# A change to a kernel

A Trainium2 kernel in raw Bass. Each change is traced through the code before it is run; then its result is given, and at the end why.

## The inputs

From the reference program:

~~~python
kernel_name = 'mk_gnn_ffn_d2_gnn_r32_bdd3d2'
~~~

The reference program's inputs, by name, type and shape:

~~~text
x: float32 [256, 512]
src: int32 [8192]
dst: int32 [8192]
L0_gnn_weight: float32 [512, 512]
L0_gnn_bias: float32 [512]
L0_ffn_g_w: float32 [64, 512]
L0_ffn_gate_bias: float32 [64]
L0_ffn_w1: float32 [66, 512, 64]
L0_ffn_w2: float32 [66, 64, 512]
L0_ffn_w3: float32 [66, 512, 64]
L1_gnn_W_l: float32 [512, 512]
L1_gnn_W_r: float32 [512, 512]
L1_gnn_b: float32 [512]
L1_ffn_ln_scale: float32 [512]
L1_ffn_ln_bias: float32 [512]
L1_ffn_shared_in_w: float32 [2048, 512]
L1_ffn_shared_out_w: float32 [512, 1024]
L1_ffn_shared_out_b: float32 [512]
L1_ffn_expert_in_w: float32 [2048, 512]
L1_ffn_expert_out_weight: float32 [8, 512, 1024]
L1_ffn_expert_out_bias: float32 [8, 512]
L1_ffn_group_gate_w: float32 [2, 512]
L1_ffn_expert_gate_w: float32 [8, 512]
L1_ffn_group_bias: float32 [2]
L1_ffn_expert_bias: float32 [8]
~~~

## The kernel

This version passes the check below. Parts that the changes do not touch are left out, as marked.

~~~python
from contextlib import ExitStack
import concourse.bass as bass
from concourse import mybir
F32 = mybir.dt.float32
F32R = mybir.dt.float32r
BF16 = mybir.dt.bfloat16
I32 = mybir.dt.int32
U32 = mybir.dt.uint32
ALU = mybir.AluOpType
ACT = mybir.ActivationFunctionType
AX = mybir.AxisListType
P = 128
TOKENS, FEATURES, EDGES = 256, 512, 8192
TILES = TOKENS // P
CHUNKS = FEATURES // P
EDGE_COLS = EDGES // P
LN_EPS = 1e-5
EXPERTS, TOP_K, PAIRS, ROUTED_PAIRS = 64, 6, 33, 32
UNITS, HIDDEN_CHUNKS, EXPERTS1, GROUPS = 16, 8, 8, 2
GATES1 = EXPERTS1 + GROUPS
SLOTS = 4
SLAB_W = 2048
PAIR_W = 1536
UNIT_W = 1024
GCN_SLAB = 0
PAIR_SLAB = 1
SAGE_R_SLAB = PAIR_SLAB + PAIRS
SAGE_L_SLAB = SAGE_R_SLAB + 1
IN_SLAB = SAGE_L_SLAB + 1
IN_SLABS = UNITS // 2
OUT_SLAB = IN_SLAB + IN_SLABS
OUT_SLABS = 2 + 2 * EXPERTS1
SLABS = OUT_SLAB + OUT_SLABS
HOT_COLS, HOT_BUFS = 4, 4
HOT_GROUPS = EDGE_COLS // HOT_COLS
HOT_ROUNDS = HOT_GROUPS // HOT_BUFS
LOOP_FIRST, LOOP_ROUNDS = 2, 7
LOOP_END = LOOP_FIRST + LOOP_ROUNDS * SLOTS
BIG = 1e30
def slab_width(s):
    return PAIR_W if PAIR_SLAB <= s < SAGE_R_SLAB else SLAB_W
def used_value(s):
    return s + 1 if s < IN_SLAB else s + 1 - IN_SLABS
def build(nc, x_in, src_in, dst_in, gcn_w_in, gcn_b_in, pairs_in, gates_in, gate_bias_in,
          sage_r_in, sage_l_in, sage_b_in, ln_scale_in, ln_bias_in, units_in, outs_in, out_bias_in,
          gate1_bias_in, out):
    with ExitStack() as ctx:
        def sb(name, shape, dt=F32):
            return ctx.enter_context(nc.sbuf_tensor(name, shape, dt))
        def sem(name):
            return ctx.enter_context(nc.semaphore(name))
        raw = [sb(f"raw{i}", [P, SLAB_W]) for i in range(SLOTS)]
# ... lines 53 to 58 left out
        sage_b = sb("sage_b", [P, FEATURES])
        gate_bias = sb("gate_bias", [P, EXPERTS])
        gate1_bias = sb("gate1_bias", [P, GATES1])
        out_bias = sb("out_bias", [EXPERTS1 + 1, FEATURES])
        ident = sb("ident", [P, P])
        diag = sb("diag", [P, TILES, TOKENS])
        iota_i = sb("iota_i", [P, TOKENS], I32)
        iota_b = sb("iota_b", [P, TOKENS, HOT_COLS], BF16)
        iota_f = sb("iota_f", [P, EXPERTS])
        minus_half = sb("minus_half", [P, TILES])
        pair_sel_f = sb("pair_sel_f", [4, P])
# ... lines 70 to 72 left out
        hot_slots = range(2, SLOTS)
        hot = [raw[slot][:].bitcast(BF16).rearrange("p (b e n j) -> p b e n j", e=2, n=TOKENS, j=HOT_COLS)[:, b]
               for slot in hot_slots for b in range(HOT_BUFS // len(hot_slots))]
        count_t = sb("count_t", [P, TILES, TOKENS])
        both_ways = sb("both_ways", [P, TILES, TOKENS])
# ... lines 78 to 93 left out
        stats = sb("stats", [P, TILES, 6])
        mean_var = sb("mean_var", [P, TILES, 2])
        var_eps = sb("var_eps", [P, TILES])
        rstd = sb("rstd", [P, TILES])
        top = sb("top", [P, TILES, 8])
        top_i = sb("top_i", [P, TILES, 8], U32)
        top_f = sb("top_f", [P, TILES, 8])
        neg_max = sb("neg_max", [P, TILES])
        exp_sum = sb("exp_sum", [P, TILES])
        exp_rec = sb("exp_rec", [P, TILES])
        probs = sb("probs", [P, TILES, EXPERTS])
        picked = sb("picked", [P, TILES, EXPERTS])
        replaced = sb("replaced", [P, TILES, EXPERTS])
        not_top = sb("not_top", [P, TILES, EXPERTS])
        comb = sb("comb", [P, TILES, EXPERTS])
        comb_parts = sb("comb_parts", [P, TILES, 2, EXPERTS], F32R)
        combT = sb("combT", [P, TOKENS], F32R)
        logits1 = sb("logits1", [P, TILES, GATES1])
        group_on = sb("group_on", [P, TILES, GROUPS])
        group_pen = sb("group_pen", [P, TILES, GROUPS])
        e1 = sb("e1", [P, TILES, EXPERTS1])
        p1 = sb("p1", [P, TILES, EXPERTS1])
        hits1 = sb("hits1", [P, TILES, 2, EXPERTS1])
        count1 = sb("count1", [P, TILES, P])
        count1T = sb("count1T", [EXPERTS1 + 1, TOKENS])
        comb1 = sb("comb1", [P, TILES, EXPERTS1])
        silu = [sb(f"silu{i}", [P, TOKENS]) for i in range(2)]
        glu = [sb(f"glu{i}", [P, TOKENS]) for i in range(2)]
        g = [sb(f"g{i}", [P, TOKENS]) for i in range(2)]
        g_hi = [sb(f"g_hi{i}", [P, TOKENS], F32R) for i in range(2)]
        g_lo = [sb(f"g_lo{i}", [P, TOKENS], F32R) for i in range(2)]
        hid = sb("hid", [P, 2 * UNITS * TOKENS], F32R)
        hid_hi, hid_lo = hid[:, 0:UNITS * TOKENS], hid[:, UNITS * TOKENS:]
        comb_rows = hid[0:4, 0:ROUTED_PAIRS * TOKENS]
        bank = [ctx.enter_context(nc.psum_tensor(f"bank{i}", [P, 512], F32)) for i in range(8)]
        y = bank[0:2]
        gate_ps = bank[2:4]
        up_ps = bank[4:6]
        misc = bank[6:8]
        pair_banks = [(gate_ps[0], up_ps[0]), (gate_ps[1], up_ps[1]), (y[0], y[1]), (misc[0], misc[1])]
        edges_in, x_in_s, consts_in = sem("edges_in"), sem("x_in"), sem("consts_in")
        raw_in = [sem(f"raw_in{i}") for i in range(SLOTS)]
# ... lines 136 to 151 left out
        comb_ready, comb_hi_done, comb_lo_done = sem("comb_ready"), sem("comb_hi_done"), sem("comb_lo_done")
        combT_ps, combT_ready, rows_in = sem("combT_ps"), sem("combT_ready"), sem("rows_in")
        up_ready, silu_done, glu_done = sem("up_ready"), sem("silu_done"), sem("glu_done")
        spread, g_done, g_hi_done, g_lo_done = sem("spread"), sem("g_done"), sem("g_hi_done"), sem("g_lo_done")
# ... lines 156 to 164 left out
        def tile_of(a, t):
            return a[:, :, t * P:(t + 1) * P]
        def low_wait(eng, s):
            eng.wait_ge(lo_done, s)
        @block.sync
        def _(sp):
            def load(slot, source, width):
                sp.dma_start(raw[slot][:, 0:width], source).then_inc(raw_in[slot], 16)
            sp.dma_start(edges_i[:, 0, :], src_in.rearrange("(p j) -> p j", p=P)).then_inc(edges_in, 16)
            sp.dma_start(edges_i[:, 1, :], dst_in.rearrange("(p j) -> p j", p=P)).then_inc(edges_in, 16)
# ... lines 175 to 217 left out
        def _(pool):
            chain = [0]
            def link(ins):
                chain[0] += 1
                ins.then_inc(pool_chain, 1)
                pool.wait_ge(pool_chain, chain[0])
# ... lines 224 to 230 left out
            def inverse_roots(n):
                for t in range(TILES):
                    pool.wait_ge(var_ready, TILES * (n - 1) + t + 1)
                    nc.gpsimd.tensor_tensor(rstd[:, t:t + 1], var_eps[:, t:t + 1], minus_half[:, t:t + 1],
                                            ALU.pow).then_inc(rstd_ready, 1)
            inverse_roots(1)
            pool.wait_ge(hi_done, GCN_SLAB + 1)
            nc.gpsimd.tensor_tensor(w_lo[0][:], raw[0][:], w_hi[0][:].bitcast(F32), ALU.subtract).then_inc(gcn_lo_done, 1)
            nc.gpsimd.tensor_copy(iota_f[:], iota_i[:, 0:EXPERTS]).then_inc(pool_const, 1)
            link(nc.gpsimd.memset(diag[:], 0.0))
            nc.gpsimd.affine_select(out=diag[:], in_=diag[:], compare_op=ALU.not_equal, fill=1.0, base=0,
# ... lines 242 to 263 left out
        def _(act):
            act.dma_start(gcn_b[:], gcn_b_in.partition_broadcast(P)).then_inc(consts_in, 16)
            act.wait_ge(pad_done, 1)
            act.dma_start(gates[:, :, 0:EXPERTS + GATES1], gates_in).then_inc(consts_in, 16)
            act.dma_start(gate_bias[:], gate_bias_in.partition_broadcast(P)).then_inc(consts_in, 16)
            act.dma_start(sage_b[:], sage_b_in.partition_broadcast(P)).then_inc(consts_in, 16)
            act.dma_start(gate1_bias[:], gate1_bias_in.partition_broadcast(P)).then_inc(consts_in, 16)
            act.dma_start(out_bias[:], out_bias_in).then_inc(consts_in, 16)
            def high(s, slot, width, used=None):
                act.wait_ge(raw_in[slot], (s - slot) * (16 // SLOTS) + 16)
                if used is not None:
                    act.wait_ge(slab_used, used)
                nc.scalar.activation(w_hi[slot][:, 0:width], raw[slot][:, 0:width], ACT.Copy).then_inc(hi_done, 1)
            def split_transposed(n):
                for t in range(TILES):
                    act.wait_ge(transposed, TILES * n + t + 1)
                    nc.scalar.activation(tile_of(zT_hi, t), misc[t][:].rearrange("p (c n) -> p c n", c=CHUNKS),
                                         ACT.Copy).then_inc(zT_hi_done, 1)
            def copy_logits(n):
                act.wait_ge(logitsT_ready, n)
                nc.scalar.activation(logitsT[:], misc[1][:, 0:TOKENS], ACT.Copy).then_inc(logitsT_copied, 1)
            high(0, 0, SLAB_W)
            split_transposed(0)
            act.wait_ge(consts_in, 16 * 6)
            nc.scalar.activation(gates_hi[:], gates[:], ACT.Copy).then_inc(gates_hi_done, 1)
            high(PAIR_SLAB, PAIR_SLAB, PAIR_W)
            for t in range(TILES):
                act.wait_ge(hot_used, HOT_GROUPS)
                nc.scalar.activation(count_t[:, t, :], gate_ps[t][:, 0:TOKENS], ACT.Copy).then_inc(count_copied, 1)
            for t, ready in enumerate((u_ps_ready, slab_used)):
                act.wait_ge(ready, 1)
                act.wait_ge(dinv_ready, 1)
                nc.scalar.activation(u_hi[:, t, :], y[t][:], ACT.Copy, scale=dinv[:, t:t + 1]).then_inc(u_hi_done, 1)
            for s in range(PAIR_SLAB + 1, SLOTS):
                high(s, s, PAIR_W)
            split_transposed(1)
            copy_logits(1)
            def act_silu(k, q, source=None):
                act.wait_ge(up_ready, k + 1)
                nc.scalar.activation(silu[q][:], (source or gate_ps[q])[:, 0:TOKENS], ACT.Silu).then_inc(silu_done, 1)
            def act_g_high(k, q, dest=None):
                act.wait_ge(g_done, k + 1)
                nc.scalar.activation(g_hi[q][:] if dest is None else dest, g[q][:], ACT.Copy).then_inc(g_hi_done, 1)
            for t in range(TILES):
                act.wait_ge(max_ready, 1)
                nc.scalar.activation(probs[:, t, :], misc[0][:, t * P:t * P + EXPERTS], ACT.Exp,
                                     bias=neg_max[:, t:t + 1], accum_out=exp_sum[:, t:t + 1]).then_inc(exp_ready, 1)
            act_silu(0, 0)
            act.wait_ge(comb_ready, TILES)
            nc.scalar.activation(comb_parts[:, :, 0, :], comb[:], ACT.Copy).then_inc(comb_hi_done, 1)
            act_g_high(0, 0)
            act.wait_ge(combT_ps, 1)
            nc.scalar.activation(combT[:], misc[0][:, 0:TOKENS], ACT.Copy).then_inc(combT_ready, 1)
            act.wait_ge(combT_ready, 1)
            for k in range(2):
                for part in range(2):
                    first = part * EXPERTS + k
                    row = 2 * k + part
                    act.dma_start(comb_rows[row:row + 1, :].bitcast(F32).rearrange("r (a n) -> r a n", n=TOKENS),
                                  combT[first:part * EXPERTS + EXPERTS:2, :].bitcast(F32)).then_inc(rows_in, 16)
            high(4, 0, PAIR_W, used=1)
            act_silu(1, 1)
            act_g_high(1, 1)
            high(5, 1, PAIR_W, used=2)
            with act.Fori(0, LOOP_ROUNDS) as i:
                for j in range(SLOTS):
                    p = SLOTS * i + (LOOP_FIRST + j)
                    act_silu(p, j % 2)
                    act_g_high(p, j % 2)
                    high(p + 4, (LOOP_FIRST + j) % SLOTS, PAIR_W, used=p + 1)
            for p in range(LOOP_END, PAIRS):
                act_silu(p, p % 2)
                act_g_high(p, p % 2)
                high(p + 4, (p + 4) % SLOTS, slab_width(p + 4), used=p + 1)
            high(IN_SLAB + 1, (IN_SLAB + 1) % SLOTS, SLAB_W, used=used_value(IN_SLAB - 3))
            split_transposed(2)
            for b in range(2):
                act.wait_ge(agg_ready, b + 1)
                nc.scalar.activation(aggT_hi[:, 2 * b:2 * b + 2, :],
                                     gate_ps[b][:].rearrange("p (c n) -> p c n", c=2), ACT.Copy).then_inc(zT_hi_done, 1)
            for s in (IN_SLAB + 2, IN_SLAB + 3):
                high(s, s % SLOTS, SLAB_W, used=used_value(s - SLOTS))
            split_transposed(3)
            copy_logits(2)
            with act.Fori(0, IN_SLABS // SLOTS) as i:
                for j in range(SLOTS):
                    for v in range(2):
                        unit = (2 * SLOTS) * i + (2 * j + v)
                        act_silu(PAIRS + unit, (PAIRS + v) % 2, pair_banks[(2 * j + v) % 4][0])
                        act_g_high(PAIRS + unit, (PAIRS + v) % 2, hid_hi[:, bass.ds(unit * TOKENS, TOKENS)])
                    high(SLOTS * i + (IN_SLAB + SLOTS + j), (IN_SLAB + j) % SLOTS, SLAB_W)
            act.wait_ge(exp1_in, 1)
            nc.scalar.activation(p1[:], e1[:], ACT.Exp).then_inc(exp1_done, 1)
            high(12 * SLOTS, 0, SLAB_W, used=used_value(11 * SLOTS))
            act.wait_ge(count1T_ps, 1)
            nc.scalar.activation(count1T[:], misc[1][0:EXPERTS1 + 1, 0:TOKENS], ACT.Copy).then_inc(count1T_ready, 1)
            with act.Fori(0, 3) as i:
                for j in range(1, SLOTS + 1):
                    high(SLOTS * i + (12 * SLOTS + j), j % SLOTS, SLAB_W, used=SLOTS * i + used_value(11 * SLOTS + j))
            for s in range(15 * SLOTS + 1, SLABS):
                high(s, s % SLOTS, SLAB_W, used=used_value(s - SLOTS))
        @block.vector
        def _(dve):
            chain = [0]
            def link(ins):
                chain[0] += 1
                ins.then_inc(dve_chain, 1)
                dve.wait_ge(dve_chain, chain[0])
            def count(ins):
                chain[0] += 1
                ins.then_inc(dve_chain, 1)
                return chain[0]
            def done(value):
                dve.wait_ge(dve_chain, value)
            def norm_stats(source, t, factor=1.0, eps=LN_EPS):
                link(nc.vector.bn_stats(stats[:, t, :], source[:, t, :]))
                link(nc.vector.bn_aggr(mean_var[:, t, :], stats[:, t, :]))
                nc.vector.tensor_scalar(var_eps[:, t:t + 1], mean_var[:, t, 1:2], factor, eps, ALU.mult,
                                        ALU.add).then_inc(var_ready, 1)
            def norm_apply(source, t, n):
                dve.wait_ge(rstd_ready, TILES * (n - 1) + t + 1)
                nc.vector.tensor_scalar(z[:, t, :], source[:, t, :], mean_var[:, t, 0:1], rstd[:, t:t + 1],
                                        ALU.subtract, ALU.mult).then_inc(z_ready, 1)
            def add_and_norm(add, n):
                link(add(0))
                norm_stats(resid, 0)
                added_1 = count(add(1))
                norm_apply(resid, 0, n)
                done(added_1)
                norm_stats(resid, 1)
                norm_apply(resid, 1, n)
            def low(s, slot, width):
                dve.wait_ge(hi_done, s + 1)
                nc.vector.tensor_tensor(w_lo[slot][:, 0:width], raw[slot][:, 0:width],
                                        w_hi[slot][:, 0:width].bitcast(F32), ALU.subtract).then_inc(lo_done, 1)
            def low_transposed(n):
                for t in range(TILES):
                    dve.wait_ge(zT_hi_done, TILES * (n if n < 3 else n + 1) + t + 1)
                    nc.vector.tensor_tensor(tile_of(zT_lo, t), misc[t][:].rearrange("p (c n) -> p c n", c=CHUNKS),
                                            tile_of(zT_hi, t).bitcast(F32), ALU.subtract).then_inc(zT_lo_done, 1)
            dve.wait_ge(edges_in, 32)
            link(nc.vector.tensor_copy(edges_b[:], edges_i[:]))
            def hot_group(group, b):
                nc.vector.tensor_tensor(
                    hot[b],
                    edges_b[:, :, bass.ds(group * HOT_COLS, HOT_COLS)].unsqueeze(2).to_broadcast([P, 2, TOKENS, HOT_COLS]),
                    iota_b[:].unsqueeze(1).to_broadcast([P, 2, TOKENS, HOT_COLS]), ALU.is_equal).then_inc(hot_ready, 1)
            dve.wait_ge(pool_const, 1)
# ... lines 412 to 428 left out
            for t in range(TILES):
                dve.wait_ge(count_copied, t + 1)
                dve.wait_ge(count_flipped, t + 1)
                link(nc.vector.tensor_tensor(both_ways[:, t, :], up_ps[t][:, 0:TOKENS], count_t[:, t, :], ALU.add))
                nc.vector.scalar_tensor_tensor(adj[:, t, :], both_ways[:, t, :], 1.0, diag[:, t, :], ALU.min, ALU.add,
                                               accum_out=deg[:, t:t + 1]).then_inc(deg_ready, 1)
            for t in range(TILES):
                link(nc.vector.tensor_reduce(in_deg[:, t:t + 1], up_ps[t][:, 0:TOKENS], axis=AX.X, op=ALU.add))
            link(nc.vector.tensor_scalar(in_deg[:], in_deg[:], 1.0, None, ALU.max))
            link(nc.vector.reciprocal(rdeg[:], in_deg[:]))
            dve.wait_ge(dinv_ready, 1)
            for t in range(TILES):
                dve.wait_ge(u_hi_done, t + 1)
                nc.vector.scalar_tensor_tensor(u_lo[:, t, :], y[t][:], dinv[:, t:t + 1], u_hi[:, t, :].bitcast(F32),
                                               ALU.mult, ALU.subtract).then_inc(u_lo_done, 1)
            dve.wait_ge(bias_added, TILES)
            def add_gcn(t):
                dve.wait_ge(gcn_ready, t + 1)
                return nc.vector.scalar_tensor_tensor(resid[:, t, :], gate_ps[t][:], dinv[:, t:t + 1], resid[:, t, :],
                                                      ALU.mult, ALU.add)
            add_and_norm(add_gcn, 2)
            low_transposed(1)
            for s in range(PAIR_SLAB, PAIR_SLAB + 2):
                low(s, s % SLOTS, PAIR_W)
            dve.wait_ge(logits_ready, 1)
            scores = misc[0][:, 0:TILES * P].rearrange("p (t e) -> p t e", e=P)[:, :, 0:EXPERTS]
            link(nc.vector.tensor_reduce(neg_max[:], scores, axis=AX.X, op=ALU.max))
            nc.vector.tensor_scalar(neg_max[:], neg_max[:], -1.0, None, ALU.mult).then_inc(max_ready, 1)
            dve.wait_ge(exp_ready, TILES)
            link(nc.vector.reciprocal(exp_rec[:], exp_sum[:]))
            step = [count(nc.vector.scalar_tensor_tensor(picked[:, t, :], probs[:, t, :], exp_rec[:, t:t + 1],
                                                         gate_bias[:], ALU.mult, ALU.add)) for t in range(TILES)]
            after = []
            for t in range(TILES):
                done(step[t])
                after.append(count(nc.vector.max(top[:, t, :], picked[:, t, :])))
            step = after
            after = []
            for t in range(TILES):
# ... lines 468 to 487 left out
            after = []
            for t in range(TILES):
                done(step[t])
                after.append(count(nc.vector.scalar_tensor_tensor(
                    replaced[:, t, :], iota_f[:], top_f[:, t, TOP_K + 1:TOP_K + 2], not_top[:, t, :],
                    ALU.is_equal, ALU.add)))
            step = after
            link(nc.vector.tensor_scalar(exp_rec[:], exp_rec[:], -1.0, None, ALU.mult))
            for t in range(TILES):
                done(step[t])
                nc.vector.scalar_tensor_tensor(comb[:, t, :], probs[:, t, :], exp_rec[:, t:t + 1], replaced[:, t, :],
                                               ALU.mult, ALU.mult).then_inc(comb_ready, 1)
            dve.wait_ge(silu_done, 1)
            nc.vector.tensor_tensor(g[0][:], silu[0][:], up_ps[0][:, 0:TOKENS], ALU.mult).then_inc(g_done, 1)
            dve.wait_ge(comb_hi_done, 1)
            nc.vector.tensor_tensor(comb_parts[:, :, 1, :], comb[:], comb_parts[:, :, 0, :].bitcast(F32),
                                    ALU.subtract).then_inc(comb_lo_done, 1)
            dve.wait_ge(g_hi_done, 1)
            nc.vector.tensor_tensor(g_lo[0][:], g[0][:], g_hi[0][:].bitcast(F32), ALU.subtract).then_inc(g_lo_done, 1)
            def gated(k, q, weighted, dest=None, source=None):
                dve.wait_ge(silu_done, k + 1)
                if weighted:
                    nc.vector.tensor_tensor(glu[q][:], silu[q][:], up_ps[q][:, 0:TOKENS], ALU.mult).then_inc(glu_done, 1)
                    dve.wait_ge(spread, k)
                    dve.wait_ge(glu_done, k)
                    nc.vector.tensor_tensor(g[q][:], glu[q][:], misc[q][:, 0:TOKENS], ALU.mult).then_inc(g_done, 1)
                else:
                    nc.vector.tensor_tensor(g[q][:], silu[q][:], source[:, 0:TOKENS], ALU.mult).then_inc(g_done, 1)
                dve.wait_ge(g_hi_done, k + 1)
                hi, lo = (g_hi[q][:], g_lo[q][:]) if dest is None else dest
                nc.vector.tensor_tensor(lo, g[q][:], hi.bitcast(F32), ALU.subtract).then_inc(g_lo_done, 1)
            low(PAIR_SLAB + 2, (PAIR_SLAB + 2) % SLOTS, PAIR_W)
            gated(1, 1, True)
            low(4, 0, PAIR_W)
            with dve.Fori(0, LOOP_ROUNDS) as i:
                for j in range(SLOTS):
                    p = SLOTS * i + (LOOP_FIRST + j)
                    gated(p, j % 2, True)
                    low(p + 3, (LOOP_FIRST + j + 3) % SLOTS, PAIR_W)
            for p in range(LOOP_END, PAIRS):
                gated(p, p % 2, True)
                if p + 3 < SAGE_L_SLAB:
                    low(p + 3, (p + 3) % SLOTS, slab_width(p + 3))
            dve.wait_ge(slab_used, SAGE_R_SLAB)
            add_and_norm(lambda t: nc.vector.tensor_tensor(resid[:, t, :], resid[:, t, :], y[t][:], ALU.add), 3)
            low_transposed(2)
            low(SAGE_L_SLAB, SAGE_L_SLAB % SLOTS, SLAB_W)
            for b in range(2):
                dve.wait_ge(zT_hi_done, 6 + b + 1)
                nc.vector.tensor_tensor(aggT_lo[:, 2 * b:2 * b + 2, :],
                                        gate_ps[b][:].rearrange("p (c n) -> p c n", c=2),
                                        aggT_hi[:, 2 * b:2 * b + 2, :].bitcast(F32), ALU.subtract).then_inc(zT_lo_done, 1)
            low(IN_SLAB, IN_SLAB % SLOTS, SLAB_W)
            dve.wait_ge(bias_added, 2 * TILES)
            for t, (ready, value) in enumerate(((sage_ready, 1), (slab_used, SAGE_R_SLAB + 1))):
                dve.wait_ge(ready, value)
                link(nc.vector.tensor_tensor(x[:, t, :], x[:, t, :], up_ps[t][:], ALU.add))
            dve.wait_ge(affine_in, 32)
            for t, (ready, value) in enumerate(((sage_ready, 2), (slab_used, SAGE_L_SLAB + 1))):
                dve.wait_ge(ready, value)
                link(nc.vector.scalar_tensor_tensor(resid[:, t, :], y[t][:], rdeg[:, t:t + 1], x[:, t, :],
                                                    ALU.mult, ALU.add))
                norm_stats(resid, t, 1.0 + LN_EPS, LN_EPS * LN_EPS)
                nc.vector.scalar_tensor_tensor(z[:, t, :], resid[:, t, :], mean_var[:, t, 0:1], ln_scale,
                                               ALU.subtract, ALU.mult).then_inc(scaled, 1)
                dve.wait_ge(rstd_ready, 3 * TILES + t + 1)
                dve.wait_ge(scaled, t + 1)
                nc.vector.scalar_tensor_tensor(z[:, t, :], z[:, t, :], rstd[:, t:t + 1], ln_bias,
                                               ALU.mult, ALU.add).then_inc(z_ready, 1)
            low_transposed(3)
            for s in (IN_SLAB + 1, IN_SLAB + 2):
                low(s, s % SLOTS, SLAB_W)
            dve.wait_ge(logits_ready, 2)
            nc.vector.tensor_tensor(
                logits1[:], misc[1][:, 0:TILES * P].rearrange("p (t e) -> p t e", e=P)[:, :, EXPERTS:EXPERTS + GATES1],
                gate1_bias[:].unsqueeze(1).to_broadcast([P, TILES, GATES1]), ALU.add).then_inc(logits1_ready, 1)
            with dve.Fori(0, IN_SLABS // SLOTS) as i:
                for j in range(SLOTS):
                    for v in range(2):
                        unit = (2 * SLOTS) * i + (2 * j + v)
                        gated(PAIRS + unit, (PAIRS + v) % 2, False, source=pair_banks[(2 * j + v) % 4][1],
                              dest=(hid_hi[:, bass.ds(unit * TOKENS, TOKENS)], hid_lo[:, bass.ds(unit * TOKENS, TOKENS)]))
                    low(SLOTS * i + (IN_SLAB + SLOTS - 1 + j), (IN_SLAB - 1 + j) % SLOTS, SLAB_W)
            dve.wait_ge(logits1_ready, 1)
            nc.vector.tensor_tensor(group_on[:, :, 0], logits1[:, :, EXPERTS1], logits1[:, :, EXPERTS1 + 1],
                                    ALU.is_ge).then_inc(dve_chain, 1)
            chain[0] += 1
            link(nc.vector.tensor_tensor(group_on[:, :, 1], logits1[:, :, EXPERTS1 + 1], logits1[:, :, EXPERTS1],
                                         ALU.is_gt))
            link(nc.vector.tensor_scalar(group_pen[:], group_on[:], BIG, -BIG, ALU.mult, ALU.add))
            def spread_group(a, t):
                return a[:, t, :].unsqueeze(2).to_broadcast([P, GROUPS, EXPERTS1 // GROUPS])
            def by_group(a, t):
                return a[:, t, 0:EXPERTS1].rearrange("p (g e) -> p g e", g=GROUPS)
            for t in range(TILES):
                link(nc.vector.tensor_tensor(by_group(e1, t), by_group(logits1, t), spread_group(group_on, t), ALU.mult))
                link(nc.vector.tensor_tensor(by_group(e1, t), by_group(e1, t), spread_group(group_pen, t), ALU.add))
            link(nc.vector.tensor_reduce(neg_max[:], e1[:], axis=AX.X, op=ALU.max))
# ... lines 586 to 589 left out
            link(nc.vector.reciprocal(exp_rec[:], exp_sum[:]))
            link(nc.vector.tensor_tensor(p1[:], p1[:], exp_rec[:].unsqueeze(2).to_broadcast([P, TILES, EXPERTS1]), ALU.mult))
            link(nc.vector.tensor_scalar(group_pen[:], group_on[:], -1.0, None, ALU.add))
            for t in range(TILES):
                link(nc.vector.tensor_tensor(by_group(e1, t), by_group(p1, t), spread_group(group_pen, t), ALU.add))
# ... lines 595 to 612 left out
            for t in range(TILES):
                dve.wait_ge(shared_ready, t + 1)
                nc.vector.tensor_tensor(resid[:, t, :], resid[:, t, :], pair_banks[0][t][:], ALU.add).then_inc(added, 1)
            def add_expert(e, q, signal):
                for t in range(TILES):
                    if t == 0:
                        dve.wait_ge(expert_ready, e + 1)
                    else:
                        dve.wait_ge(slab_used, 2 * e + used_value(OUT_SLAB + 3))
                    dve.wait_ge(added, TILES * e + (t + 1))
                    nc.vector.scalar_tensor_tensor(resid[:, t, :], pair_banks[1 - q][t][:],
                                                   comb1[:, t, bass.ds(e, 1)], resid[:, t, :],
                                                   ALU.mult, ALU.add).then_inc(signal, 1)
            with dve.Fori(0, 3) as i:
                for q in range(2):
# ... lines 628 to 634 left out
        def _(pe):
            def product(dest, left, right, start, stop):
                (lh, ll), (rh, rl) = left, right
                nc.tensor.matmul(dest, lh, rh, start=start, stop=False)
                nc.tensor.matmul(dest, lh, rl, start=False, stop=False)
                return nc.tensor.matmul(dest, ll, rh, start=False, stop=stop)
            def parts(a, index):
                return a[0][index], a[1][index]
            def transpose_tokens(n):
                for t in range(TILES):
                    pe.wait_ge(z_ready, TILES * n + t + 1)
                    for c in range(CHUNKS):
                        last = nc.tensor.transpose(misc[t][:, c * P:(c + 1) * P], z[:, t, c * P:(c + 1) * P], ident[:])
                    last.then_inc(transposed, 1)
            activ, agg = (zT_hi, zT_lo), (aggT_hi, aggT_lo)
            def dense(dest, left, s, ready):
                slot = s % SLOTS
                pe.wait_ge(hi_done, s + 1)
                low_wait(pe, s)
                for t, signal in enumerate((ready, slab_used)):
                    dense_tile(dest[t], left, slot, t, signal)
            def dense_tile(dest, left, slot, t, signal):
                for c in range(CHUNKS):
                    last = product(dest[:], parts(left, (slice(None), c, slice(t * P, (t + 1) * P))),
                                   (w_hi[slot][:, c * FEATURES:(c + 1) * FEATURES],
                                    w_lo[slot][:, c * FEATURES:(c + 1) * FEATURES]), c == 0, c == CHUNKS - 1)
                last.then_inc(signal, 1)
            def gate_and_up(slot, offset, banks):
                for k, dest in enumerate(banks):
                    for c in range(CHUNKS):
                        at = offset + (k * CHUNKS + c) * P
                        last = product(dest[:, 0:TOKENS], (w_hi[slot][:, at:at + P], w_lo[slot][:, at:at + P]),
                                       parts(activ, (slice(None), c, slice(None))), c == 0, c == CHUNKS - 1)
                last.then_inc(up_ready, 1)
                return last
            def count_group(group, b, start=False, stop=False):
                pe.wait_ge(hot_ready, group + 1)
                for j in range(HOT_COLS):
                    for t in range(TILES):
                        last = nc.tensor.matmul(gate_ps[t][:, 0:TOKENS], hot[b][:, 0, t * P:(t + 1) * P, j],
                                                hot[b][:, 1, :, j], start=start and j == 0,
                                                stop=stop and j == HOT_COLS - 1)
                last.then_inc(hot_used, 1)
            def count_round(r):
                for b in range(HOT_BUFS):
                    count_group(HOT_BUFS * r + b, b, start=r == 0 and b == 0,
                                stop=r == HOT_ROUNDS - 1 and b == HOT_BUFS - 1)
# ... lines 682 to 711 left out
            def router(n):
                pe.wait_ge(zT_hi_done, TILES * n)
                pe.wait_ge(zT_lo_done, TILES * n)
                for c in range(CHUNKS):
                    last = product(misc[1][:, 0:TOKENS], parts((gates_hi, gates_lo), (slice(None), c, slice(None))),
                                   parts(activ, (slice(None), c, slice(None))), c == 0, c == CHUNKS - 1)
                last.then_inc(logitsT_ready, 1)
            def router_flip(n, dest):
                pe.wait_ge(logitsT_copied, n)
                for t in range(TILES):
                    last = nc.tensor.transpose(dest[:, t * P:(t + 1) * P], logitsT[:, t * P:(t + 1) * P], ident[:])
                last.then_inc(logits_ready, 1)
            router(2)
            def pair_in(p, slot, q):
                s = p + PAIR_SLAB
                pe.wait_ge(hi_done, s + 1)
                low_wait(pe, s)
                return gate_and_up(slot, 0, (gate_ps[q], up_ps[q]))
            def pair_spread(p, q):
                nc.tensor.matmul(misc[q][:, 0:TOKENS], pair_sel[:], comb_rows[:, bass.ds((p - 1) * TOKENS, TOKENS)],
                                 start=True, stop=True).then_inc(spread, 1)
            def pair_out(p, slot, q, start=False, stop=False):
                pe.wait_ge(g_lo_done, p + 1)
                for t in range(TILES):
                    last = product(y[t][:], (g_hi[q][:, t * P:(t + 1) * P], g_lo[q][:, t * P:(t + 1) * P]),
                                   (w_hi[slot][:, 2 * FEATURES:PAIR_W], w_lo[slot][:, 2 * FEATURES:PAIR_W]), start, stop)
                last.then_inc(slab_used, 1)
                return last
            router_flip(1, misc[0])
            pair_in(0, 1, 0)
            pair_in(1, 2, 1)
            pe.wait_ge(comb_hi_done, 1)
            pe.wait_ge(comb_lo_done, 1)
            for t in range(TILES):
                last = nc.tensor.transpose(misc[0][:, t * P:(t + 1) * P],
                                           comb_parts[:, t, :, :].rearrange("p a e -> p (a e)").bitcast(F32), ident[:])
            last.then_inc(combT_ps, 1)
            pair_out(0, 1, 0, start=True)
            pe.wait_ge(rows_in, 64)
            pe.wait_ge(pair_sel_done, 1)
            pair_spread(1, 1)
            pair_in(2, 3, 0)
            pair_spread(2, 0)
            pair_out(1, 2, 1)
            with pe.Fori(0, LOOP_ROUNDS) as i:
                for j in range(SLOTS):
                    p = SLOTS * i + (LOOP_FIRST + j)
                    slot = (LOOP_FIRST + j + PAIR_SLAB) % SLOTS
                    pair_in(p + 1, (slot + 1) % SLOTS, (j + 1) % 2)
                    pair_spread(p + 1, (j + 1) % 2)
                    pair_out(p, slot, j % 2)
            for p in range(LOOP_END, PAIRS):
                if p + 1 < PAIRS:
                    pair_in(p + 1, (p + 2) % SLOTS, (p + 1) % 2)
                    pair_spread(p + 1, (p + 1) % 2)
                pair_out(p, (p + 1) % SLOTS, p % 2, stop=p == PAIRS - 1)
            transpose_tokens(2)
            for b in range(2):
                for c in (2 * b, 2 * b + 1):
                    for s in range(TILES):
                        at = (c % 2) * TOKENS
                        last = nc.tensor.matmul(gate_ps[b][:, at:at + TOKENS], z[:, s, c * P:(c + 1) * P],
                                                count_t[:, s, :], start=s == 0, stop=s == TILES - 1)
                last.then_inc(agg_ready, 1)
            pe.wait_ge(zT_lo_done, 6)
            dense(up_ps, activ, SAGE_R_SLAB, sage_ready)
            pe.wait_ge(zT_lo_done, 8)
            dense(y, agg, SAGE_L_SLAB, sage_ready)
            transpose_tokens(3)
            router(5)
            router_flip(2, misc[1])
            with pe.Fori(0, IN_SLABS // SLOTS) as i:
                for j in range(SLOTS):
# ... lines 785 to 787 left out
                    for v in range(2):
                        k = (2 * SLOTS) * i + (PAIRS + 2 * j + v)
                        pe.wait_ge(g_lo_done, k - 3)
                        if (j, v) == (1, 1):
                            pe.wait_ge(logits1_ready, 1)
                        gate_and_up((IN_SLAB + j) % SLOTS, v * UNIT_W, pair_banks[(2 * j + v) % 4])
            def hidden(unit, t):
                at = unit * TOKENS + t * P
                return hid_hi[:, at:at + P], hid_lo[:, at:at + P]
            def out_half(first_unit, dest, s, slot, half, stop=True, ready=None):
                pe.wait_ge(hi_done, s + half + 1)
                low_wait(pe, s + half)
                for t in range(TILES):
                    for c in range(CHUNKS):
                        last = product(dest[t][:], hidden(first_unit + half * CHUNKS + c, t),
                                       (w_hi[slot + half][:, c * FEATURES:(c + 1) * FEATURES],
                                        w_lo[slot + half][:, c * FEATURES:(c + 1) * FEATURES]),
                                       half == 0 and c == 0, stop and half == 1 and c == CHUNKS - 1)
                    if t == 0 and ready is not None:
                        last.then_inc(ready, 1)
                last.then_inc(slab_used, 1)
            def expert_half(s, slot, q, half):
                out_half(HIDDEN_CHUNKS, pair_banks[1 - q], s, slot, half, ready=expert_ready if half == 1 else None)
            def add_biases(dest):
                pe.wait_ge(count1_ready, 1)
                for n in range(TILES):
                    last = nc.tensor.transpose(misc[1][:, n * P:(n + 1) * P], count1[:, n, :], ident[:])
                last.then_inc(count1T_ps, 1)
                pe.wait_ge(count1T_ready, 1)
                for t in range(TILES):
                    nc.tensor.matmul(dest[t][:], count1T[:, t * P:(t + 1) * P], out_bias[:], start=False,
                                     stop=True).then_inc(shared_ready, 1)
            pe.wait_ge(g_lo_done, PAIRS + UNITS - 3)
            for half in range(2):
                out_half(0, pair_banks[0], OUT_SLAB, 0, half, stop=False)
            pe.wait_ge(g_lo_done, PAIRS + UNITS)
            first = OUT_SLAB + 2
            expert_half(first, first % SLOTS, 0, 0)
# ... lines 826 to 836 left out
_OUT = ((TOKENS, FEATURES), "float32")
def _slabs(**a):
    import numpy as np
    def chunks(w):
        k, n = w.shape
        return w.reshape(k // P, P, n).transpose(1, 0, 2).reshape(P, -1)
    def pair_in(w):
        return w.reshape(PAIRS, 2, CHUNKS, P, 64).transpose(0, 3, 2, 1, 4).reshape(PAIRS, P, -1)
    def units(w):
        return w.reshape(2, HIDDEN_CHUNKS, P, CHUNKS, P).transpose(1, 4, 0, 3, 2).reshape(HIDDEN_CHUNKS, P, -1)
    def outs(w):
        e = w.shape[0]
        return w.transpose(0, 2, 1).reshape(e, 2, CHUNKS, P, FEATURES).transpose(0, 1, 3, 2, 4).reshape(2 * e, P, -1)
# ... lines 850 to 865 left out
def kernel(**inputs):
# ... lines 867 to 871 left out
    for name, a in _slabs(**{k: np.asarray(v) for k, v in inputs.items()}).items():
        a = np.ascontiguousarray(a)
        arrays[f"in_{name}"] = a
        args.append(nc.dram_tensor(f"in_{name}", a.shape, mybir.dt.from_np(a.dtype), kind="ExternalInput").ap())
    args.append(nc.dram_tensor("out", _OUT[0], mybir.dt.from_np(np.dtype(_OUT[1])), kind="ExternalOutput").ap())
# ... lines 877 to 879 left out
~~~

## The check

Each version is built for the chip and then run in the instruction-level simulator with its race detector on. The run must end, and the outputs must be finite and agree with the reference within bounds. A version can fail by a data race, a semaphore race, a deadlock, NaN or inf, wrong values, a read of memory that it has not written, or a refusal by the build. The simulator fills memory that was never written with NaN and refuses most reads of bytes that still belong to an earlier tile.

## Change 1, to the kernel above

~~~diff
--- before.py
+++ after.py
@@ -34,7 +34,7 @@
 HOT_COLS, HOT_BUFS = 4, 4
 HOT_GROUPS = EDGE_COLS // HOT_COLS
 HOT_ROUNDS = HOT_GROUPS // HOT_BUFS
-LOOP_FIRST, LOOP_ROUNDS = 2, 7
+LOOP_FIRST, LOOP_ROUNDS = 3, 6
 LOOP_END = LOOP_FIRST + LOOP_ROUNDS * SLOTS
 BIG = 1e30
 def slab_width(s):
@@ -106,7 +106,8 @@
         replaced = sb("replaced", [P, TILES, EXPERTS])
         not_top = sb("not_top", [P, TILES, EXPERTS])
         comb = sb("comb", [P, TILES, EXPERTS])
-        comb_parts = sb("comb_parts", [P, TILES, 2, EXPERTS], F32R)
+        comb_parts = sb("comb_parts", [P, TILES, 2, 2, ROUTED_PAIRS], F32R)
+        comb_by_place = comb[:].rearrange("p t (a k) -> p t k a", k=2)
         combT = sb("combT", [P, TOKENS], F32R)
         logits1 = sb("logits1", [P, TILES, GATES1])
         group_on = sb("group_on", [P, TILES, GROUPS])
@@ -310,26 +311,25 @@
                                      bias=neg_max[:, t:t + 1], accum_out=exp_sum[:, t:t + 1]).then_inc(exp_ready, 1)
             act_silu(0, 0)
             act.wait_ge(comb_ready, TILES)
-            nc.scalar.activation(comb_parts[:, :, 0, :], comb[:], ACT.Copy).then_inc(comb_hi_done, 1)
+            nc.scalar.activation(comb_parts[:, :, :, 0, :], comb_by_place, ACT.Copy).then_inc(comb_hi_done, 1)
             act_g_high(0, 0)
             act.wait_ge(combT_ps, 1)
             nc.scalar.activation(combT[:], misc[0][:, 0:TOKENS], ACT.Copy).then_inc(combT_ready, 1)
             act.wait_ge(combT_ready, 1)
-            for k in range(2):
-                for part in range(2):
-                    first = part * EXPERTS + k
-                    row = 2 * k + part
-                    act.dma_start(comb_rows[row:row + 1, :].bitcast(F32).rearrange("r (a n) -> r a n", n=TOKENS),
-                                  combT[first:part * EXPERTS + EXPERTS:2, :].bitcast(F32)).then_inc(rows_in, 16)
+            act.dma_start(comb_rows.bitcast(F32).rearrange("r (a n) -> r a n", n=TOKENS),
+                          combT[:].bitcast(F32)).then_inc(rows_in, 16)
+            act_silu(1, 1)
             high(4, 0, PAIR_W, used=1)
-            act_silu(1, 1)
             act_g_high(1, 1)
             high(5, 1, PAIR_W, used=2)
+            act_silu(2, 0)
+            act_g_high(2, 0)
+            high(6, 2, PAIR_W, used=3)
             with act.Fori(0, LOOP_ROUNDS) as i:
                 for j in range(SLOTS):
                     p = SLOTS * i + (LOOP_FIRST + j)
-                    act_silu(p, j % 2)
-                    act_g_high(p, j % 2)
+                    act_silu(p, (LOOP_FIRST + j) % 2)
+                    act_g_high(p, (LOOP_FIRST + j) % 2)
                     high(p + 4, (LOOP_FIRST + j) % SLOTS, PAIR_W, used=p + 1)
             for p in range(LOOP_END, PAIRS):
                 act_silu(p, p % 2)
@@ -441,6 +441,7 @@
                 dve.wait_ge(u_hi_done, t + 1)
                 nc.vector.scalar_tensor_tensor(u_lo[:, t, :], y[t][:], dinv[:, t:t + 1], u_hi[:, t, :].bitcast(F32),
                                                ALU.mult, ALU.subtract).then_inc(u_lo_done, 1)
+            low(PAIR_SLAB, PAIR_SLAB, PAIR_W)
             dve.wait_ge(bias_added, TILES)
             def add_gcn(t):
                 dve.wait_ge(gcn_ready, t + 1)
@@ -448,8 +449,8 @@
                                                       ALU.mult, ALU.add)
             add_and_norm(add_gcn, 2)
             low_transposed(1)
-            for s in range(PAIR_SLAB, PAIR_SLAB + 2):
-                low(s, s % SLOTS, PAIR_W)
+            for s in range(PAIR_SLAB + 1, SLOTS):
+                low(s, s, PAIR_W)
             dve.wait_ge(logits_ready, 1)
             scores = misc[0][:, 0:TILES * P].rearrange("p (t e) -> p t e", e=P)[:, :, 0:EXPERTS]
             link(nc.vector.tensor_reduce(neg_max[:], scores, axis=AX.X, op=ALU.max))
@@ -500,32 +501,36 @@
             dve.wait_ge(silu_done, 1)
             nc.vector.tensor_tensor(g[0][:], silu[0][:], up_ps[0][:, 0:TOKENS], ALU.mult).then_inc(g_done, 1)
             dve.wait_ge(comb_hi_done, 1)
-            nc.vector.tensor_tensor(comb_parts[:, :, 1, :], comb[:], comb_parts[:, :, 0, :].bitcast(F32),
+            nc.vector.tensor_tensor(comb_parts[:, :, :, 1, :], comb_by_place, comb_parts[:, :, :, 0, :].bitcast(F32),
                                     ALU.subtract).then_inc(comb_lo_done, 1)
             dve.wait_ge(g_hi_done, 1)
             nc.vector.tensor_tensor(g_lo[0][:], g[0][:], g_hi[0][:].bitcast(F32), ALU.subtract).then_inc(g_lo_done, 1)
-            def gated(k, q, weighted, dest=None, source=None):
-                dve.wait_ge(silu_done, k + 1)
-                if weighted:
-                    nc.vector.tensor_tensor(glu[q][:], silu[q][:], up_ps[q][:, 0:TOKENS], ALU.mult).then_inc(glu_done, 1)
-                    dve.wait_ge(spread, k)
-                    dve.wait_ge(glu_done, k)
-                    nc.vector.tensor_tensor(g[q][:], glu[q][:], misc[q][:, 0:TOKENS], ALU.mult).then_inc(g_done, 1)
-                else:
-                    nc.vector.tensor_tensor(g[q][:], silu[q][:], source[:, 0:TOKENS], ALU.mult).then_inc(g_done, 1)
+            def multiply(p, q):
+                dve.wait_ge(silu_done, p + 1)
+                nc.vector.tensor_tensor(glu[q][:], silu[q][:], up_ps[q][:, 0:TOKENS], ALU.mult).then_inc(glu_done, 1)
+            def split_g(k, hi, lo, q):
                 dve.wait_ge(g_hi_done, k + 1)
-                hi, lo = (g_hi[q][:], g_lo[q][:]) if dest is None else dest
                 nc.vector.tensor_tensor(lo, g[q][:], hi.bitcast(F32), ALU.subtract).then_inc(g_lo_done, 1)
-            low(PAIR_SLAB + 2, (PAIR_SLAB + 2) % SLOTS, PAIR_W)
-            gated(1, 1, True)
+            def weigh(p, q):
+                dve.wait_ge(spread, p)
+                dve.wait_ge(glu_done, p)
+                nc.vector.tensor_tensor(g[q][:], glu[q][:], misc[q][:, 0:TOKENS], ALU.mult).then_inc(g_done, 1)
+                split_g(p, g_hi[q][:], g_lo[q][:], q)
+            multiply(1, 1)
             low(4, 0, PAIR_W)
+            weigh(1, 1)
+            multiply(2, 0)
+            weigh(2, 0)
+            low(5, 1, PAIR_W)
             with dve.Fori(0, LOOP_ROUNDS) as i:
                 for j in range(SLOTS):
                     p = SLOTS * i + (LOOP_FIRST + j)
-                    gated(p, j % 2, True)
+                    multiply(p, (LOOP_FIRST + j) % 2)
+                    weigh(p, (LOOP_FIRST + j) % 2)
                     low(p + 3, (LOOP_FIRST + j + 3) % SLOTS, PAIR_W)
             for p in range(LOOP_END, PAIRS):
-                gated(p, p % 2, True)
+                multiply(p, p % 2)
+                weigh(p, p % 2)
                 if p + 3 < SAGE_L_SLAB:
                     low(p + 3, (p + 3) % SLOTS, slab_width(p + 3))
             dve.wait_ge(slab_used, SAGE_R_SLAB)
@@ -565,8 +570,12 @@
                 for j in range(SLOTS):
                     for v in range(2):
                         unit = (2 * SLOTS) * i + (2 * j + v)
-                        gated(PAIRS + unit, (PAIRS + v) % 2, False, source=pair_banks[(2 * j + v) % 4][1],
-                              dest=(hid_hi[:, bass.ds(unit * TOKENS, TOKENS)], hid_lo[:, bass.ds(unit * TOKENS, TOKENS)]))
+                        q = (PAIRS + v) % 2
+                        dve.wait_ge(silu_done, unit + (PAIRS + 1))
+                        nc.vector.tensor_tensor(g[q][:], silu[q][:], pair_banks[(2 * j + v) % 4][1][:, 0:TOKENS],
+                                                ALU.mult).then_inc(g_done, 1)
+                        split_g(PAIRS + unit, hid_hi[:, bass.ds(unit * TOKENS, TOKENS)],
+                                hid_lo[:, bass.ds(unit * TOKENS, TOKENS)], q)
                     low(SLOTS * i + (IN_SLAB + SLOTS - 1 + j), (IN_SLAB - 1 + j) % SLOTS, SLAB_W)
             dve.wait_ge(logits1_ready, 1)
             nc.vector.tensor_tensor(group_on[:, :, 0], logits1[:, :, EXPERTS1], logits1[:, :, EXPERTS1 + 1],
@@ -744,22 +753,27 @@
             pe.wait_ge(comb_lo_done, 1)
             for t in range(TILES):
                 last = nc.tensor.transpose(misc[0][:, t * P:(t + 1) * P],
-                                           comb_parts[:, t, :, :].rearrange("p a e -> p (a e)").bitcast(F32), ident[:])
+                                           comb_parts[:, t].rearrange("p k part a -> p (k part a)").bitcast(F32), ident[:])
             last.then_inc(combT_ps, 1)
             pair_out(0, 1, 0, start=True)
-            pe.wait_ge(rows_in, 64)
+            pair_in(2, 3, 0)
+            pe.wait_ge(rows_in, 16)
             pe.wait_ge(pair_sel_done, 1)
             pair_spread(1, 1)
-            pair_in(2, 3, 0)
             pair_spread(2, 0)
+            pe.wait_ge(glu_done, 1)
+            pair_in(3, 0, 1)
             pair_out(1, 2, 1)
+            pair_spread(3, 1)
+            pair_out(2, 3, 0)
             with pe.Fori(0, LOOP_ROUNDS) as i:
                 for j in range(SLOTS):
                     p = SLOTS * i + (LOOP_FIRST + j)
                     slot = (LOOP_FIRST + j + PAIR_SLAB) % SLOTS
-                    pair_in(p + 1, (slot + 1) % SLOTS, (j + 1) % 2)
-                    pair_spread(p + 1, (j + 1) % 2)
-                    pair_out(p, slot, j % 2)
+                    q = (LOOP_FIRST + j) % 2
+                    pair_in(p + 1, (slot + 1) % SLOTS, 1 - q)
+                    pair_spread(p + 1, 1 - q)
+                    pair_out(p, slot, q)
             for p in range(LOOP_END, PAIRS):
                 if p + 1 < PAIRS:
                     pair_in(p + 1, (p + 2) % SLOTS, (p + 1) % 2)
~~~

### Trace

1. Diff in order.
- `LOOP_FIRST, LOOP_ROUNDS` go from 2, 7 to 3, 6. `LOOP_END` goes from 30 to 27.
- `comb_parts` becomes [P,2,2,2,32], still 128 columns per tile. `comb_by_place` is a view of `comb`.
- ACT: new layout for the high part, one DMA into `comb_rows` in place of four, `act_silu(1, 1)` before `high(4)`, pair 2 peeled, loop parity now `(LOOP_FIRST + j) % 2`.
- DVE: `low(1)` moves before `bias_added` and `low(3)` before the router scores. `gated` splits into `multiply`, `weigh`, `split_g`. Pairs 1 and 2 are peeled. The unit loop is inlined.
- PE: `rows_in` 16, `pair_in(2)` earlier, a new `glu_done` wait, `pair_in(3)`, `pair_spread(3)` and `pair_out(2)` peeled, loop parity reworked.

2. Loop ranges. The loop covers p = 3 + 4i + j, so 3..26, and the tail covers 27..32.
- ACT: pair 2 gives slab 6 in slot 2. The loop gives p+4 = 7 (slot 3), 8 (slot 0), up to 30 (slot 2). The tail starts with 31 in slot 3.
- DVE lows: 1; 2, 3; 4; 5; loop 6..29; tail 30..34. No slab is skipped or repeated, so `lo_done` still equals the slab number that `low_wait` asks for.
- PE: j = 0 gives slot (3+0+1)%4 = 0, which is slab 4 of pair 3. `pair_in(4)` uses slot 1, slab 5. For p = 26 (j = 3) the slot is 3, slab 27. The tail's p = 27 uses slot 0.
- Parity: p = 3 gives q = 1, p = 26 gives q = 0, and the tail's 27%2 = 1. All three engines agree.

3. Does the moved `low(PAIR_SLAB, ...)` hang? It needs `hi_done` 2. ACT issues `high(PAIR_SLAB, ...)` before the `count_t` copies, and DVE has already passed `count_copied` and `u_hi_done`, which come from later instructions on that FIFO queue. `hot` occupies raw[2] and raw[3], not raw[1]. `low(2)` and `low(3)` follow `low_transposed(1)`, whose `zT_hi_done` comes after both highs on ACT. No cycle there.

4. Is the comb layout right? `"p t (a k) -> p t k a"` puts expert 2a+k at (k, a). The parts go to column k*64 + part*32 + a. Each operand has three free dims, [2,2,32], the same number that `hot_group` uses in a `tensor_tensor`. ACT writes part 0 and DVE, after `comb_hi_done`, writes part 1, so the whole tile is written before the transpose waits on both.
The transpose flattens 128 contiguous columns, hence combT row = 32*(2k+part) + a. The old code sent `combT[part*64+k : : 2]` to row 2k+part, place a, which is the same expert and row. `pair_sel` therefore needs no change.

5. Is the single DMA legal? Destination is [4,32,256], source [128,256]: 32768 elements each. Row-major order sends source partition 32r+a to row r, columns a*256 onwards. The Trainium skill's DMA page warns against later dims stepping partitions. Here the source steps partitions only in dim 0, and the destination's `a` and `n` stay inside its row of 8192 elements. The old transfer already paired unequal ranks, [1,32,256] with [32,256], though regrouping 128 into 4×32 goes further than dropping a size-1 dim. No printed line shows a shape check refusing this; the builder's behaviour remains a small risk.
One DMA adds 16, and `pe.wait_ge(rows_in, 16)` asks for the full count. The Trainium skill says the full 16 means all data has landed. ACT waits on `combT_ready` before issuing.

6. PE prologue, is each bank free?
- `pair_in(2, 3, 0)` overwrites gate_ps[0] and up_ps[0]. `pair_out(0)` waited `g_lo_done` 1, which follows the read of up_ps[0], itself after silu 0. Its slab 3 needs `hi_done` 4 and `lo_done` 3, supplied by the moved low.
- `pair_spread(2, 0)` overwrites misc[0]. Its last reader is the combT copy, finished before the DMA and so before `rows_in` 16.
- `pair_in(3, 0, 1)` overwrites gate_ps[1] and up_ps[1] before `pair_out(1)`, so `g_lo_done` 2 does not protect it. The added `pe.wait_ge(glu_done, 1)` does: `multiply(1, 1)` is the reader of up_ps[1], and it runs after `silu_done` 2, meaning gate_ps[1] was read.
- `pair_spread(3, 1)` overwrites misc[1] after `pair_out(1)` waited `g_lo_done` 2, past `weigh(1)`.

7. Could the early `pair_in(3)` deadlock? It needs `hi_done` 5 and `lo_done` 4. ACT runs `act_silu(1, 1)`, then `high(4, used=1)`; neither needs pair 1's weighted result. DVE runs `multiply(1, 1)`, then `low(4)`, before `weigh(1)`. Then `weigh(1)` has spread 1, `g_high(1)` follows `high(4)`, and `pair_out(1)` gets `g_lo_done` 2.
Of PE's work, `high(5, used=2)` needs only `pair_out(0)`. `act_silu(2, 0)` has `up_ready` 3, then `multiply(2)`, `weigh(2)` with spread 2, `g_lo_done` 3, `pair_out(2)`. `low(5)` needs `hi_done` 6, given before silu 2. `high(6, used=3)` needs `pair_out(1)`. The chain runs through.

8. SBUF reuse.
- `weigh(2)` rewrites g[0] and g_lo[0] after spread 2. That matmul follows `pair_out(0)` on PE, and matmuls complete in program order by the Trainium skill. g_hi[0] is rewritten only after `g_done` 3, behind the same spread.
- `weigh(3)` waits spread 3, issued after `pair_out(1)`, the last reader of g_lo[1].
- silu[0] is rewritten by silu 2 after ACT passed `g_done` 1; silu[1] by silu 3 after `g_done` 2.
- glu[1] is rewritten by `multiply(3)` after `split_g(1)` waited `g_hi_done` 2, which needs the read of glu[1] to have completed.
- `glu_done` counts p for `multiply(p)`, so `weigh` waiting for p covers its own producer.

9. Steady state, p = 3: `pair_in(4)` takes banks 0 after `pair_out(2)` waited `g_lo_done` 3. `pair_spread(4)` takes misc[0] after `weigh(2)` read it. `pair_out(3)` waits `g_lo_done` 4. A middle p = 14 (i = 2, j = 3): slot 3, slab 15, q = 0, and `high(18, 2)`, with 18%4 = 2. At p = 26: `pair_in(27)` takes slot 0, slab 28, whose low was issued at p = 25.

10. Unit loop: `unit + (PAIRS + 1)` equals the old `k + 1`. q, source, hi and lo are the same, and `split_g(PAIRS + unit, ...)` waits the same `g_hi_done`. Nothing changes there.

11. The SP load loop is left out. Whether it uses `LOOP_FIRST` is not visible, and no verdict rests on it. The printed `raw_in` thresholds stay consistent: slab 7, slot 3 gives 32.

12. The riskiest new access is the early write of gate_ps[1] and up_ps[1] by `pair_in(3)`, closed by `pe.wait_ge(glu_done, 1)`. The remaining doubts are the regrouped DMA shapes and the unseen loads. The forecast is that this version passes.

Verdict before the run: it passes the check (chance of passing: 82 in 100).

### Result

The version passed the check.

## Why change 1 passed

A near version read memory that it had not written, or went out of bounds:

~~~text
RuntimeError: Attempt to read data for sbuf tensor w_hi2 (id: 12) accessed memory that's partially uninitialized
~~~

From that version to this one:

~~~diff
--- before.py
+++ after.py
@@ -35,5 +35,5 @@
 HOT_GROUPS = EDGE_COLS // HOT_COLS
 HOT_ROUNDS = HOT_GROUPS // HOT_BUFS
-LOOP_FIRST, LOOP_ROUNDS = 3, 7
+LOOP_FIRST, LOOP_ROUNDS = 3, 6
 LOOP_END = LOOP_FIRST + LOOP_ROUNDS * SLOTS
 BIG = 1e30
~~~

The place most easily broken is where the loop hands over to the tail. In the loop ACT calls `high(p + 4, (LOOP_FIRST + j) % SLOTS, PAIR_W, used=p + 1)`, always 1536 columns. The tail uses `slab_width(p + 4)`, which gives 2048 from `SAGE_R_SLAB` = 34.

With `LOOP_FIRST, LOOP_ROUNDS = 3, 6` the loop runs p = 3..26, so its highs end at slab 30. Slab 34 comes at p = 30 in the tail and is written at full width.

The near version, with 7 rounds, runs p = 3..30. At p = 30 it issues slab 34 into slot 34 % 4 = 2 with `PAIR_W`. Slot 2 had held only pair slabs 2, 6, ..., 30, so columns 1536..2047 of `w_hi2` were never written. That is the tensor the message calls "partially uninitialized". The message names no instruction. The reader is likely DVE's tail `low(p + 3, (p + 3) % SLOTS, slab_width(p + 3))` at p = 31, which reads 2048 columns; PE's `dense` on slab 34 comes later, behind `low_wait`.

The deciding rule comes from the code and the message: `LOOP_END - 1 + 4` must stay below 34. Here it is 30. The old 2, 7 gave 33.

The reordered prologue also holds: `pe.wait_ge(glu_done, 1)` keeps `pair_in(3, 0, 1)` off `up_ps[1]` until `multiply(1, 1)` has read it.

On a chip. No chip run of this version is shown, and a pass in the simulator leaves that open.

The trace in hindsight. The forecast was right. Steps 6 to 8 decided it for the peeled prologue, and they close the bank and deadlock risks.

Step 2 has the bounds right ("up to 30 (slot 2)", tail from 31), but it checks only slab order, slots and parity. It leaves out the width, `PAIR_W` in the loop against `slab_width` in the tail, which is where the near version broke. Step 12 therefore ranks another access as the riskiest.

The result settles step 5's doubt over the regrouped DMA shapes: the build took them, and the values agree. Step 11's doubt over the left-out loads is settled as to the outcome, not as to how those lines read.

To carry over. When a software-pipelined loop's first index or trip count changes, compute the furthest slab its lookahead reaches and check that this slab still has the width fixed in the loop body. Here `LOOP_END + 3` must stay below `SAGE_R_SLAB`, since a wider slab prepared in the loop leaves its last columns unwritten.
